# A change to a kernel

A Trainium2 kernel in raw Bass. Each change is traced through the code before it is run; then its result is given, and at the end why.

## The inputs

From the reference program:

~~~python
kernel_name = 'mk_perceiver_d1_seqx_r4_9c2898'
~~~

The reference program's inputs, by name, type and shape:

~~~text
x: float32 [16, 64, 1024]
ctx_4096: float32 [16, 1024, 1024]
L0_xattn_x1_scale: float32 [1]
L0_xattn_x1_zp: float32 [1]
L0_xattn_x2_scale: float32 [1]
L0_xattn_x2_zp: float32 [1]
L0_attn_Wqkv: float32 [1024, 1088]
L0_attn_Wo: float32 [1024, 1024]
L0_ffn_weight: float32 [1024, 1024]
L0_ffn_bias: float32 [1024]
L0_ffn_gate_w: float32 [8, 1024]
L0_ffn_in_channel_scale: float32 [8, 1024]
L0_ffn_out_channel_scale: float32 [8, 1024]
~~~

## The kernel

This version passes the check below. Parts that the changes do not touch are left out, as marked.

~~~python
from contextlib import ExitStack
import numpy as np
import concourse.bass as bass
from concourse import mybir
F32 = mybir.dt.float32
F16 = mybir.dt.float16
BF16 = mybir.dt.bfloat16
FP8 = mybir.dt.float8e4
I16 = mybir.dt.int16
I32 = mybir.dt.int32
ALU = mybir.AluOpType
ACT = mybir.ActivationFunctionType
AX = mybir.AxisListType
P = 128
B, S, H = 16, 64, 1024
TILES = B * S // P
NH, D = 32, 32
NQKV = NH * D + 2 * D
KT = H // P
E = 8
HALF = 512
EPS = 1e-5
NEG_INF = -1e30
SCALE = float(D) ** -0.5
C_W, C_LN, C_ATT, C_XS = 256.0, 1024.0, 16.0, 16.0
FILL = 4
ITEMS = 8
RING = 4
UNITS = 66
def alibi_table():
    base = 2.0 ** (-2.0 ** (-(np.log2(NH) - 3)))
    slopes = (base ** np.arange(1, NH + 1, dtype=np.float64)).astype(np.float32)
    pos = np.arange(S, dtype=np.float32)
    d = pos[None, :] - pos[:, None]
    t = slopes.reshape(4, 2, 4).transpose(1, 0, 2)[:, None, :, :, None] * d[None, :, None, None, :]
    t = np.where(d[None, :, None, None, :] <= 0, t, np.float32(NEG_INF))
    return np.ascontiguousarray(t.reshape(P, NH // 2 * S).astype(np.float32))
class Step:
    T_ORDER = [("M", "PT00"), ("M", "PT01"), ("M", "PT10"), ("M", "PT11"), ("M", "Ta0"), ("M", "Ta1"),
               ("F", "T10"), ("F", "T11"), ("M", "T20"), ("M", "T21"), ("F", "Tk"), ("M", "rl"),
               ("F", "Tq0"), ("N", "T0"), ("F", "Tq1"), ("M", "rT"), ("M", "is0"), ("M", "is1")]
    def __init__(self, i, j, offset, used):
        self.i, self.j, self.offset, self.used = i, j, offset, used
        fixed = isinstance(i, int)
        self.next = not fixed or i + 1 < TILES
        self.front = not fixed or 0 <= i < TILES
        self.middle = not fixed or 1 <= i <= TILES
        self.back = not fixed or i >= 2
        has = {"N": self.next, "F": self.front, "M": self.middle}
        self.names = [n for r, n in self.T_ORDER if has[r]]
    def parity(self, ahead=0):
        return (self.offset + ahead) % 2
    def pair(self, ahead=0):
        return self.j + (self.offset + ahead) // 2
    def is_step(self, *steps):
        return isinstance(self.i, int) and self.i in steps
    def bank(self, name):
        return (self.used[0] + self.names.index(name)) % 2
    def turn(self, name):
        return (self.used[0] + self.names.index(name)) // 2 + self.used[1]
    def last_bank(self, back):
        return (self.used[0] + 1 + back) % 2
    def turns_before(self, bank):
        return (self.used[0] + 1 - bank) // 2 + self.used[1]
def plain_step(i):
    n = 0
    for k in range(-1, i):
        has = {"N": k + 1 < TILES, "F": 0 <= k < TILES, "M": 1 <= k <= TILES}
        n += sum(has[r] for r, _ in Step.T_ORDER)
    return Step(i, 0, i, (n, 0))
def loop_step(j, offset):
    first, per = plain_step(1).used[0], len(Step.T_ORDER) // 2
    return Step(j * 2 + offset, j, offset, (first, (j * 2 + (offset - 1)) * per))
class Chain:
    def __init__(self, e, sem, per_round):
        self.e, self.sem, self.per_round = e, sem, per_round
        self.n, self.rounds = 0, 0
    def link(self, ins):
        ins.then_inc(self.sem, 1)
        self.n += 1
        self.e.wait_ge(self.sem, self.rounds + self.n)
def run_steps(e, first_half, second_half, chain=None):
    second_half(plain_step(-1))
    for i in range(FILL):
        first_half(plain_step(i))
        second_half(plain_step(i)) if i < FILL - 1 else None
    rounds = (TILES - FILL) // 2
    start = chain.n if chain else 0
    with e.Fori(0, rounds) as j:
        if chain:
            chain.rounds = j * chain.per_round
        for u in range(2):
            second_half(loop_step(j, FILL - 1 + u))
            first_half(loop_step(j, FILL + u))
        if chain:
            assert chain.n - start == chain.per_round, chain.n - start
    if chain:
        chain.n, chain.rounds = start + rounds * chain.per_round, 0
    for i in range(TILES - 1, TILES + 2):
        second_half(plain_step(i))
        if i < TILES + 1:
            first_half(plain_step(i + 1))
def at_least(e, sem, value):
    if not isinstance(value, int) or value > 0:
        e.wait_ge(sem, value)
def build(nc, x, context, s1_in, z1_in, s2_in, z2_in, wqkv, wo, w_t, bias, gate_t, in_scale,
          out_scale, alibi, part_mask, out):
    ctx = ExitStack()
    with ctx:
        def sb(name, shape, dt):
            return ctx.enter_context(nc.sbuf_tensor(name, shape, dt))
        def sem(name):
            return ctx.enter_context(nc.semaphore(name))
# ... lines 114 to 136 left out
        X = [sb(f"X{k}", [P, H], F32) for k in range(2)]
        XN = sb("XN", [P, H], F32)
        X2 = sb("X2", [P, H], F32)
        XL = sb("XL", [P, H], F32)
# ... lines 141 to 151 left out
        PT = [sb(f"PT_{p}", [P, 2, HALF], F16) for p in ("hi", "lo")]
# ... lines 153 to 162 left out
        rstack = sb("rstack", [P, 4, E], F16)
        rT = sb("rT", [4 * E, P], F16)
        C = ctx.enter_context(nc.psum_tensor("C", [P, 2, HALF], F32))
        T = ctx.enter_context(nc.psum_tensor("T", [P, 2, HALF], F32))
        R = ctx.enter_context(nc.psum_tensor("R", [P, 4, HALF], F32))
# ... lines 168 to 198 left out
        s_sc = sem("s_sc")
        s_stt = sem("s_stt")
        s_mx = sem("s_mx")
        s_sub = [sem(f"s_sub{b}") for b in range(2)]
        s_exp = sem("s_exp")
# ... lines 204 to 214 left out
        s_rl = sem("s_rl")
        s_nmx = sem("s_nmx")
        s_rexp = sem("s_rexp")
        s_rst = sem("s_rst")
        s_rT = sem("s_rT")
        s_is = sem("s_is")
        s_xs = sem("s_xs")
        s_xshi = sem("s_xshi")
        s_os = sem("s_os")
        s_ose = sem("s_ose")
        s_ffn = sem("s_ffn")
        s_fe = sem("s_fe")
        s_y = sem("s_y")
        s_free = [sem(f"s_free{k}") for k in range(2)]
        s_dve = sem("s_dve")
        s_step = sem("s_step")
        s_pool = sem("s_pool")
        x_v = x.rearrange("b s h -> (b s) h").rearrange("(t p) h -> t p h", p=P)
        out_v = out.rearrange("b s h -> (b s) h").rearrange("(t p) h -> t p h", p=P)
        ctx_v = context.rearrange("b (p k) n -> b p (k n)", k=KT)
        wqkv_v = wqkv.rearrange("(k p) n -> p k n", p=P)
        wo_v = wo.rearrange("(k p) n -> p k n", p=P)
        wt_v = w_t.rearrange("(k p) n -> p k n", p=P)
        pieces = {0: [("qkv", k) for k in range(KT)],
                  1: [("wo", k) for k in range(KT // 2)] + [("ffn", k) for k in range(KT // 2)]}
        def uses(t, c):
            more = 0 if isinstance(t, int) and t == 0 else 2 if isinstance(t, int) and t == 1 else 4
            return t * 2 + (c // RING + more)
        def subtract_max(e, s, h, b):
            rows = Pr[:, b, h * HALF:(h + 1) * HALF].rearrange("p (g k) -> p g k", k=S)
            e.wait_ge(s_mx, (s.i - 1) * 4 + 2 * h + b + 1)
            e.tensor_tensor(rows, rows, mx[:, b, 8 * h:8 * h + 8].unsqueeze(2).broadcast_to([P, 8, S]),
                            ALU.subtract).then_inc(s_sub[b], 1)
        def attT_half(part, h):
            return attT[part][:, 4 * h:4 * h + 4, :].rearrange("p g (b t) -> p b g t", b=2)
        in_raw = X2[0:4 * E, :]
        out_raw = ln2T[0:4 * E, :, :].rearrange("p k t -> p (k t)")
        block = ctx.enter_context(nc.Block())
        @block.sync
        def _(e):
            def load_piece(slot, use, dst, src):
                at_least(e, s_rf[slot], use)
                e.dma_start(dst, src).then_inc(s_ld[slot], 16)
            e.dma_start(quant[:, 0:1], s1_in.rearrange("(o c) -> o c", o=1).broadcast_to([P, 1]))\
                .then_inc(s_quant, 16)
            e.dma_start(quant[:, 1:2], z1_in.rearrange("(o c) -> o c", o=1).broadcast_to([P, 1]))\
                .then_inc(s_quant, 16)
            e.dma_start(quant[:, 2:3], s2_in.rearrange("(o c) -> o c", o=1).broadcast_to([P, 1]))\
                .then_inc(s_quant, 16)
            e.dma_start(quant[:, 3:4], z2_in.rearrange("(o c) -> o c", o=1).broadcast_to([P, 1]))\
                .then_inc(s_quant, 16)
            def first_half(s):
                if not s.front:
                    return
                if s.is_step(1):
                    e.dma_start(bias_sb[:, :], bias.rearrange("(o n) -> o n", o=1)
                                .broadcast_to([P, H])).then_inc(s_bias, 16)
                for c in range(ITEMS):
                    pair, b = divmod(c, 2)
                    src = ctx_v[bass.ds(s.i * 2 + b, 1), :, pair * 2 * H:(pair + 1) * 2 * H]
                    load_piece(c % RING, uses(s.i, c), ring[:, c % RING, :],
                               src.rearrange("o p n -> (o p) n"))
                if s.is_step(*pieces):
                    for n, (kind, k) in enumerate(pieces[s.i]):
                        slot = n % RING
                        if kind == "qkv":
                            dst, src = ring[:, slot, 0:NQKV], wqkv_v[:, k, :]
                        else:
                            dst = ring[:, slot, :].rearrange("p (k n) -> p k n", k=2)
                            src = (wo_v if kind == "wo" else wt_v)[:, 2 * k:2 * k + 2, :]
                        load_piece(slot, uses(s.i, ITEMS - 1) + 1 + n // RING, dst, src)
                if s.is_step(0):
                    for dst, src in ((alibi_sb[:, :], alibi), (mask_sb[:, :], part_mask),
                                     (gate_sb[:, :, :], gate_t.rearrange("(k p) e -> p k e", p=P))):
                        e.dma_start(dst, src).then_inc(s_const, 16)
                    for dst, src in ((in_raw, in_scale), (out_raw, out_scale)):
                        for k in range(4):
                            e.dma_start(dst[k * E:(k + 1) * E, :], src).then_inc(s_const, 16)
            run_steps(e, first_half, lambda s: None)
            e.wait_ge(s_out, 16 * TILES)
        ALL_CONST = 16 * (3 + 8)
        @block.gpsimd
        def _(e):
            chain = Chain(e, s_pool, 12)
            link = chain.link
            e.memset(rs[:, 3:4], 0.0).then_inc(s_warm, 1)
            for m in (ident, ident_b, ident_h):
                link(e.memset(m[:, :], 0.0))
                link(e.affine_select(out=m[:, :], in_=m[:, :], compare_op=ALU.not_equal,
                                     fill=1.0, base=0, pattern=[[-1, P]], channel_multiplier=1))
            for m in (*kbd, *vbd):
                link(e.memset(m[:, :, :], 0.0))
            for h in range(2):
                link(e.memset(vbd[0][h * S:(h + 1) * S, :, 2 * D + h:2 * D + h + 1], 1.0))
            for k, value in enumerate((-0.5, EPS, 1.0, C_LN)):
                link(e.memset(consts[:, k:k + 1], value))
            e.nop().then_inc(s_init, 1)
            def inv_std(k, t, factor):
                e.wait_ge(s_st[k], t + 1)
                link(e.tensor_tensor(rstd[k][:, 0:1], mv[k][:, 1:2], consts[:, 1:2], ALU.add))
                link(e.tensor_tensor(rstd[k][:, 1:2], rstd[k][:, 0:1], consts[:, 0:1], ALU.pow))
                e.tensor_tensor(rstd[k][:, 2:3], rstd[k][:, 1:2], consts[:, factor:factor + 1],
                                ALU.mult).then_inc(s_rstd[k], 1)
            def first_half(s):
                if s.middle:
                    subtract_max(e, s, 0, 1)
                    subtract_max(e, s, 1, 1)
                for n in range(2):
                    if s.back:
                        cols = slice(n * HALF, (n + 1) * HALF)
                        e.wait_ge(s_fe, (s.i - 2) * 2 + n + 1)
                        if n == 0:
                            e.wait_ge(s_x2b, s.i - 1)
                        e.tensor_tensor(X2[:, cols], X2[:, cols], XL[:, cols], ALU.add).then_inc(s_y, 1)
            def second_half(s):
                if s.front:
                    inv_std(1, s.i, 3)
                if s.next:
                    inv_std(0, s.i + 1, 2)
                if s.middle:
                    inv_std(2, s.i - 1, 2)
                if s.middle:
                    if s.is_step(1):
                        e.wait_ge(s_bias, 16)
                    e.wait_ge(s_xl2, s.i)
                    e.tensor_tensor(X2[:, :], X2[:, :], bias_sb[:, :], ALU.add).then_inc(s_x2b, 1)
                if s.next:
                    e.wait_ge(s_row, s.i + 2)
                    at_least(e, s_x2, s.i * 2)
                    e.tensor_tensor(X[s.parity(1)][:, :], XN[:, :], rowsum[:, 1:2].broadcast_to([P, H]), ALU.add)\
                        .then_inc(s_xc, 1)
            run_steps(e, first_half, second_half, chain)
        @block.scalar
        def _(e):
            def hi_part(dst, src, scale, done):
                e.activation(dst, src, ACT.Identity, scale=scale).then_inc(done, 1)
            def load_x(s):
                at_least(e, s_xc, s.i + 1)
                e.dma_start(XN[:, :], x_v[bass.ds(s.i + 1, 1)].rearrange("o p h -> (o p) h"))\
                    .then_inc(s_x, 16)
            def conv(t, c):
                slot, use = c % RING, uses(t, c)
                e.wait_ge(s_ld[slot], (use + 1) * 16)
                at_least(e, s_clip, t * ITEMS + c - 1)
                e.activation(i16[:, c % 2, :], ring[:, slot, :], ACT.Identity, scale=qR2,
                             bias=qZ2s).then_inc(s_rf[slot], 1)
            def weights(s, wanted, first=0, count=KT):
                for n, (kind, k) in enumerate(pieces[s.i]):
                    slot = n % RING
                    if kind != wanted or not first <= k < first + count:
                        continue
                    e.wait_ge(s_ld[slot], (uses(s.i, ITEMS - 1) + 2 + n // RING) * 16)
                    if kind == "qkv":
                        dst, src, f, sc = Wqkv[0][:, k, :], ring[:, slot, 0:NQKV], ACT.Identity, C_W
                    else:
                        src = ring[:, slot, :].rearrange("p (k n) -> p k n", k=2)
                        dst = (Wo[0] if kind == "wo" else sgn)[:, 2 * k:2 * k + 2, :]
                        f, sc = (ACT.Identity, C_W) if kind == "wo" else (ACT.Sign, 1.0)
                    if kind == "ffn":
                        e.activation(dst, src, f, scale=sc, saturate=False).then_inc(s_rf[slot], 1)
                    else:
                        e.activation(dst, src, f, scale=sc).then_inc(s_whi, 1)
# ... lines 377 to 404 left out
            def t1_hi(s, c):
                e.wait_ge(s_T1, s.i * 2 + c + 1)
                if c == 0:
                    at_least(e, s_ffn, (s.i - 1) * 2)
                hi_part(T16[0][:, 4 * c:4 * c + 4, :].rearrange("p k t -> p (k t)"),
                        T[:, s.bank(f"T1{c}"), :], 1.0, s_t1hi)
            dq = 1.0 / (C_W * C_LN)
            def q_copy(s, n):
                e.wait_ge(s_qkv, s.i * 3 + n + 2)
                e.activation(q_sb[:, n * HALF:(n + 1) * HALF], R[:, 2 + n, :], ACT.Identity,
                             scale=dq).then_inc(s_q, 1)
# ... lines 416 to 427 left out
            def t2_copy(s, c):
                m = s.i - 1
                e.wait_ge(s_T2, m * 2 + c + 1)
                hi_part(ln2T[:, 4 * c:4 * c + 4, :].rearrange("p k t -> p (k t)"),
                        T[:, s.bank(f"T2{c}"), :], 1.0, s_free[s.bank(f"T2{c}")])
            def q_hi(s, c):
                e.wait_ge(s_Tq, s.i * 3 + (c + 1) % 3 + 1)
                if c == 2:
                    at_least(e, s_sc, s.i * 4)
                if c < 2:
                    hi_part(qT[0][:, :, 4 * c:4 * c + 4, :].rearrange("p b g t -> p g b t"),
                            T[:, s.bank(f"Tq{c}"), :].rearrange("p (g b t) -> p g b t", b=2, t=S),
                            1.0, s_qhi)
                else:
                    for j in range(4):
                        last = e.activation(kbd[0][32 * j:32 * j + 32, :, S * j:S * j + S],
                                            T[32 * j:32 * j + 32, s.bank("Tk"), 0:P]
                                            .rearrange("p (b k) -> p b k", b=2), ACT.Identity)
                    last.then_inc(s_qhi, 1)
            def t0_copy(s):
                bank = s.bank("T0")
                e.wait_ge(s_T0, s.i + 2)
                at_least(e, s_ctx, s.i * 4 + 4)
                e.activation(aT[:, :, :].rearrange("p k t -> p (k t)"), T[:, bank, :].bitcast(BF16),
                             ACT.Identity).then_inc(s_free[bank], 1)
            def router_exp(s):
                m = s.i - 1
                e.wait_ge(s_nmx, m + 1)
                e.activation(rt[:, E:2 * E], rt[:, 0:E], ACT.Exp, bias=rs[:, 0:1]).then_inc(s_rexp, 1)
            def rt_copy(s):
                m = s.i - 1
                e.wait_ge(s_rT, m + 1)
                at_least(e, s_os, m)
                hi_part(rT[:, :], T[0:4 * E, s.bank("rT"), :].bitcast(F16)[:, 0:P], 1.0,
                        s_free[s.bank("rT")])
            def xs_hi(s, c):
                m = s.i - 1
                e.wait_ge(s_xs, m * 2 + c + 1)
                if c == 0 and s.front:
                    e.wait_ge(s_qkv, s.i * 3 + 3)
                if c == 0 and not s.front:
                    e.wait_ge(s_ffn, m * 2)
                hi_part(T16[0][:, 4 * c:4 * c + 4, :], ln2T[:, 4 * c:4 * c + 4, :], 1.0, s_xshi)
            def prepare_scales():
                e.wait_ge(s_const, ALL_CONST)
                e.activation(insc[:, :], in_raw, ACT.Identity).then_inc(s_prepa, 1)
                e.activation(outsc[:, :], out_raw, ACT.Identity).then_inc(s_prepa, 1)
# ... lines 475 to 478 left out
            def first_half(s):
                f, m, b = s.front, s.middle, s.back
                if f:
                    conv(s.i, 6)
                if b:
                    outscale_copy(s)
                if m:
                    exp(s, 0, 0)
                    exp(s, 0, 1)
                    pt_hi(s, 0, 0)
                    pt_hi(s, 0, 1)
            def second_half(s):
                f, m, b, n = s.front, s.middle, s.back, s.next
                if n and not s.is_step(-1):
                    load_x(s)
                if m:
                    exp(s, 1, 0)
                    exp(s, 1, 1)
                    pt_hi(s, 1, 0)
                    pt_hi(s, 1, 1)
                if f:
                    conv(s.i, 7)
                if m:
                    ta_hi(s, 0)
                if s.is_step(1):
                    weights(s, "wo", 0, 2)
                if m:
                    ta_hi(s, 1)
                if s.is_step(1):
                    weights(s, "wo", 2, 2)
                if b:
                    store(s)
                late = s.is_step(1)
                usual = n and not s.is_step(0, 1)
                if usual:
                    conv(s.i + 1, 0)
                    conv(s.i + 1, 1)
                if usual and f:
                    conv(s.i + 1, 2)
                if s.is_step(0):
                    weights(s, "qkv", 0, KT // 2)
                if f:
                    t1_hi(s, 0)
                    t1_hi(s, 1)
                if s.is_step(0):
                    weights(s, "qkv", KT // 2)
                    conv(s.i + 1, 0)
                    conv(s.i + 1, 1)
                    conv(s.i + 1, 2)
                if f:
                    kv_copy(s)
                if late:
                    weights(s, "ffn")
                if s.is_step(-1):
                    conv(s.i + 1, 2)
                if usual:
                    conv(s.i + 1, 3)
                if usual and f:
                    conv(s.i + 1, 4)
                if f:
                    q_copy(s, 0)
                if m:
                    t2_copy(s, 0)
                    t2_copy(s, 1)
                if f:
                    q_hi(s, 2)
                if usual and f:
                    conv(s.i + 1, 5)
                if m:
                    router_exp(s)
                if f:
                    q_hi(s, 0)
                if n:
                    t0_copy(s)
                if s.is_step(-1):
                    conv(s.i + 1, 4)
                    conv(s.i + 1, 5)
                if f:
                    q_copy(s, 1)
                if s.is_step(0):
                    conv(s.i + 1, 3)
                if late:
                    conv(s.i + 1, 0)
                    conv(s.i + 1, 1)
                if f:
                    q_hi(s, 1)
                if s.is_step(0):
                    conv(s.i + 1, 4)
                    conv(s.i + 1, 5)
                    prepare_scales()
                if m:
                    rt_copy(s)
                if late:
                    conv(s.i + 1, 2)
                if m:
                    xs_hi(s, 0)
                    xs_hi(s, 1)
                if late:
                    conv(s.i + 1, 3)
                    conv(s.i + 1, 4)
                    conv(s.i + 1, 5)
            run_steps(e, first_half, second_half)
        @block.vector
        def _(e):
            chain = Chain(e, s_dve, 2 * LINKS)
            link = chain.link
            def lo_part(dst, src, hi, scale, done):
                if scale == 1.0:
                    e.tensor_tensor(dst, src, hi, ALU.subtract).then_inc(done, 1)
                else:
                    e.scalar_tensor_tensor(dst, src, scale, hi, ALU.mult, ALU.subtract)\
                        .then_inc(done, 1)
            e.wait_ge(s_quant, 4 * 16)
            link(e.reciprocal(qR2, qS2))
            link(e.tensor_scalar(qZ2s, qZ2, -128.0, None, ALU.add))
            e.tensor_tensor(qS12, qS1, qS2, ALU.mult).then_inc(s_prep, 1)
            e.wait_ge(s_prep, 1)
            link(e.reciprocal(qR1, qS1))
            link(e.tensor_scalar(zi32[:, :], qZ1, 0.0, 255.0, ALU.max, ALU.min))
            link(e.tensor_copy(qZi, zi32[:, :]))
            link(e.tensor_tensor(qF, qZi, qZ1, ALU.subtract))
            link(e.tensor_scalar(zflag[:, :], qF, 0.0, None, ALU.not_equal))
            link(e.scalar_tensor_tensor(qC, qZ2s, -1.0, qS12, ALU.mult, ALU.mult))
            link(e.tensor_scalar(qKf, qF, float(H), None, ALU.mult))
            link(e.tensor_copy(zfrac[:, 0, :], qF.broadcast_to([P, S])))
            link(e.tensor_tensor(qT1, qF, zfrac[:, 0, 0:1], ALU.subtract))
            link(e.tensor_copy(zfrac[:, 1, :], qT1.broadcast_to([P, S])))
# ... lines 606 to 608 left out
            def prepare_scales():
                for k, (raw, sc) in enumerate(((in_raw, insc), (out_raw, outsc))):
                    e.wait_ge(s_prepa, k + 1)
                    link(e.tensor_tensor(raw, raw, sc[:, :], ALU.subtract))
                    link(e.tensor_scalar(raw, raw, mask_sb[:, 1:2], None, ALU.mult))
                    ins = e.scalar_tensor_tensor(sc[:, :], sc[:, :], mask_sb[:, 0:1], raw,
                                                 ALU.mult, ALU.add)
                    ins.then_inc(s_prep, 1)
            def weights(s, first=0, count=KT):
                for n, (kind, k) in enumerate(pieces[s.i]):
                    slot = n % RING
                    if kind == "ffn" or not first <= k < first + count:
                        continue
                    e.wait_ge(s_whi, {0: 0, 1: KT}[s.i] + n + 1)
                    if kind == "qkv":
                        hi, lo, src = Wqkv[0][:, k, :], Wqkv[1][:, k, :], ring[:, slot, 0:NQKV]
                    else:
                        hi, lo = (w[:, 2 * k:2 * k + 2, :] for w in Wo)
                        src = ring[:, slot, :].rearrange("p (k n) -> p k n", k=2)
                    lo_part(lo, src, hi, C_W, s_rf[slot])
# ... lines 629 to 656 left out
            def stats0(s):
                e.wait_ge(s_x, (s.i + 2) * 16)
                stats(0, XN, lambda h: None)
            def clip(t, c):
                slot = c % RING
                e.wait_ge(s_rf[slot], uses(t, c) + 1)
                at_least(e, s_ctx, t * 4 + c // 2 - 1)
                e.tensor_scalar(b16[:, slot, :, :].rearrange("p k n -> p (k n)"), i16[:, c % 2, :],
                                -128.0, 127.0, ALU.max, ALU.min).then_inc(s_clip, 1)
# ... lines 666 to 687 left out
                        at = (slice(h * S, (h + 1) * S), b, slice(h * D, (h + 1) * D))
                        last = e.scalar_tensor_tensor(vbd[1][at], C[b * S:(b + 1) * S, 0, D:2 * D],
                                                      1.0 / (C_W * C_LN), vbd[0][at],
                                                      ALU.mult, ALU.subtract)
                last.then_inc(s_v, 1)
            def q_lo(s, c):
                e.wait_ge(s_qhi, s.i * 3 + (c + 1) % 3 + 1)
                if c < 2:
                    bank = s.bank(f"Tq{c}")
                    hi, lo = (t[:, :, 4 * c:4 * c + 4, :].rearrange("p b g t -> p g b t") for t in qT)
                    lo_part(lo, T[:, bank, :].rearrange("p (g b t) -> p g b t", b=2, t=S), hi, 1.0,
                            s_free[bank])
                else:
                    bank = s.bank("Tk")
                    for j in range(4):
                        at = (slice(32 * j, 32 * j + 32), slice(None), slice(S * j, S * j + S))
                        last = e.tensor_tensor(kbd[1][at], T[32 * j:32 * j + 32, bank, 0:P]
                                               .rearrange("p (b k) -> p b k", b=2), kbd[0][at],
                                               ALU.subtract)
                    last.then_inc(s_free[bank], 1)
            def scores_in(t, h, b):
                e.wait_ge(s_sc, t * 4 + 2 * h + b + 1)
                if isinstance(t, int) and t == 0:
                    e.wait_ge(s_const, ALL_CONST)
                at_least(e, s_PT, t * 4)
                cols = slice(h * HALF, (h + 1) * HALF)
                e.scalar_tensor_tensor(Pr[:, b, cols], R[:, 2 * b + h, :], SCALE, alibi_sb[:, cols],
                                       ALU.mult, ALU.add).then_inc(s_stt, 1)
            def row_max(s, h, b):
                e.wait_ge(s_stt, (s.i - 1) * 4 + 2 * h + b + 1)
                e.tensor_reduce(mx[:, b, 8 * h:8 * h + 8], Pr[:, b, h * HALF:(h + 1) * HALF]
                                .rearrange("p (g k) -> p g k", k=S), AX.X, ALU.max).then_inc(s_mx, 1)
            def pt_lo(s, h, b):
                bank = s.bank(f"PT{h}{b}")
                e.wait_ge(s_pthi, (s.i - 1) * 4 + 2 * h + b + 1)
                lo_part(PT[1][:, b, :], T[:, bank, :], PT[0][:, b, :], 1.0, s_free[bank])
            def attn_rows(s, h, b):
                n = (s.i - 1) * 4 + 2 * h + b
                e.wait_ge(s_pv, n + 1)
                at_least(e, s_an, n)
                u = R[:, 2 * b + h, 0:4 * UNITS].rearrange("p (u w) -> p u w", w=UNITS)
                link(e.reciprocal(rcp[:, :, :], u[:, :, 2 * D:UNITS]))
                o = tok[:, (2 * b + h) * 256:(2 * b + h + 1) * 256]
                e.tensor_tensor(o.rearrange("p (u h d) -> p u h d", u=4, h=2),
                                u[:, :, 0:2 * D].rearrange("p u (h d) -> p u h d", h=2),
                                rcp[:, :, :].unsqueeze(3).broadcast_to([P, 4, 2, D]),
                                ALU.mult).then_inc(s_an, 1)
            def ta_lo(s, h):
                bank = s.bank(f"Ta{h}")
                e.wait_ge(s_tahi, (s.i - 1) * 2 + h + 1)
                for b in range(2):
                    last = e.scalar_tensor_tensor(
                        attT_half(1, h)[:, b, :, :],
                        T[:, bank, b * 256:(b + 1) * 256].rearrange("p (g t) -> p g t", t=S),
                        C_ATT, attT_half(0, h)[:, b, :, :], ALU.mult, ALU.subtract)
                last.then_inc(s_free[bank], 1)
            def x2(s, n):
                m = s.i - 1
# ... lines 746 to 751 left out
            def stats2(s):
                stats(2, X2, lambda h: e.wait_ge(s_x2, (s.i - 1) * 2 + h + 1))
# ... lines 754 to 769 left out
                link(e.tensor_reduce(rs[:, 1:2], rt[:, E:2 * E], AX.X, ALU.add))
                link(e.reciprocal(rs[:, 2:3], rs[:, 1:2]))
                link(e.tensor_scalar(rt[:, 2 * E:3 * E], rt[:, E:2 * E], rs[:, 2:3], None, ALU.mult))
                at_least(e, s_rT, m)
                r2 = rt[:, 2 * E:3 * E].unsqueeze(1).broadcast_to([P, 2, E])
                link(e.tensor_copy(rstack[:, 0:2, :], r2))
                e.tensor_tensor(rstack[:, 2:4, :], r2, rstack[:, 0:2, :], ALU.subtract)\
                    .then_inc(s_rst, 1)
            def xs(s, c):
                m, bank, sl = s.i - 1, s.bank(f"is{c}"), slice(4 * c, 4 * c + 4)
                e.wait_ge(s_is, m * 2 + c + 1)
                rows = ln2T[:, sl, :].rearrange("p k t -> p (k t)")
                e.scalar_tensor_tensor(rows, T[:, bank, :], C_XS, rows, ALU.mult, ALU.mult)\
                    .then_inc(s_xs, 1)
            def xs_lo(s, c):
                m, bank, sl = s.i - 1, s.bank(f"is{c}"), slice(4 * c, 4 * c + 4)
                e.wait_ge(s_xshi, m * 2 + c + 1)
                lo_part(T16[1][:, sl, :], ln2T[:, sl, :], T16[0][:, sl, :], 1.0, s_free[bank])
            def result(s, n):
                t = s.i - 2
                cols = slice(n * HALF, (n + 1) * HALF)
                e.wait_ge(s_ose, t + 1)
                e.wait_ge(s_ffn, t * 2 + n + 1)
                e.scalar_tensor_tensor(XL[:, cols], R[:, 2 + n, :], 1.0 / C_XS, XL[:, cols],
                                       ALU.mult, ALU.mult).then_inc(s_fe, 1)
            def first_half(s):
                f, m, b = s.front, s.middle, s.back
                if m:
                    row_max(s, 0, 0)
                    subtract_max(e, s, 0, 0)
                    row_max(s, 0, 1)
                    scores_in(s.i - 1, 1, 1)
                    row_max(s, 1, 0)
                    subtract_max(e, s, 1, 0)
                    pt_lo(s, 0, 0)
                    row_max(s, 1, 1)
                    pt_lo(s, 0, 1)
                if b:
                    result(s, 0)
                if m:
                    attn_rows(s, 0, 0)
                    attn_rows(s, 0, 1)
                if m:
                    pt_lo(s, 1, 0)
                    pt_lo(s, 1, 1)
                if b:
                    result(s, 1)
                if f:
                    clip(s.i, 6)
                if m:
                    ta_lo(s, 0)
                if f:
                    clip(s.i, 7)
                if m:
                    attn_rows(s, 1, 0)
                    attn_rows(s, 1, 1)
            def second_half(s):
                f, m, n = s.front, s.middle, s.next
                late = s.is_step(1)
                if s.is_step(-1):
                    stats0(s)
                    norm0(s)
                    clip(0, 0)
                if f:
                    x1(s)
                if s.is_step(0, 1):
                    weights(s, 0, 2)
                if m:
                    ta_lo(s, 1)
                if f:
                    norm1(s)
                if s.is_step(0, 1):
                    weights(s, 2, 2)
                if n and not s.is_step(-1):
                    stats0(s)
                if n and not s.is_step(-1, 0, 1):
                    clip(s.i + 1, 0)
                if m:
                    x2(s, 0)
                if n and not s.is_step(-1, 0, 1):
                    clip(s.i + 1, 1)
                if f:
                    t1_lo(s, 0)
                    t1_lo(s, 1)
                if s.is_step(0):
                    weights(s, 4, 4)
                    norm0(s)
                    clip(s.i + 1, 0)
                if s.is_step(-1, 0):
                    clip(s.i + 1, 1)
                if m:
                    x2(s, 1)
                    stats2(s)
                if s.is_step(0):
                    clip(s.i + 1, 2)
                if f:
                    v_lo(s)
                def second_norm():
                    if m:
                        norm2(s)
                def third_clip():
                    if not late:
                        clip(s.i + 1, 2)
                if s.is_step(-1):
                    third_clip()
                elif n and not s.is_step(0):
                    norm0(s, (second_norm, third_clip))
                else:
                    second_norm()
                if n and not s.is_step(0, 1):
                    clip(s.i + 1, 3)
                if f:
                    q_lo(s, 2)
                if m:
                    router_max(s)
                    router_probs(s)
                if f:
                    q_lo(s, 0)
                if s.is_step(0):
                    clip(s.i + 1, 3)
                if late:
                    clip(s.i + 1, 0)
                    clip(s.i + 1, 1)
                if n and not late:
                    clip(s.i + 1, 4)
                    clip(s.i + 1, 5)
                if f:
                    q_lo(s, 1)
                    scores_in(s.i, 0, 0)
                    scores_in(s.i, 0, 1)
                if s.is_step(0):
                    prepare_scales()
                if late:
                    clip(s.i + 1, 2)
                if m:
                    xs(s, 0)
                    xs(s, 1)
                    xs_lo(s, 0)
                    xs_lo(s, 1)
                if late:
                    clip(s.i + 1, 3)
                if f:
                    scores_in(s.i, 1, 0)
                if late:
                    clip(s.i + 1, 4)
                    clip(s.i + 1, 5)
            run_steps(e, first_half, second_half, chain)
        @block.tensor
        def _(e):
            e.wait_ge(s_init, 1)
            e.wait_ge(s_prep, 2)
            uneven = e.alloc_register("uneven")
            e.reg_load(uneven, zflag[0:1, 0:1])
            low, high = range(KT // 2), range(KT // 2, KT)
            def k_low(ks):
                return ks[0] == 0
            def bank_for(s, name):
                bank = s.bank(name)
                at_least(e, s_free[bank], s.turn(name))
                return bank
            def emptied(s, name):
                e.wait_ge(s_free[s.bank(name)], s.turn(name) + 1)
            def split_product(dst, lhs, rhs, first, last):
                e.matmul(dst, lhs[0], rhs[0], start=first, stop=False)
                e.matmul(dst, lhs[0], rhs[1], start=False, stop=False)
                return e.matmul(dst, lhs[1], rhs[0], start=False, stop=last)
            def t0(s):
                bank = bank_for(s, "T0")
                e.wait_ge(s_a, s.i + 2)
                rows = a16[:, :].rearrange("p (c k) -> p k c", k=KT)
                for k in range(KT):
                    last = e.transpose(T[:, bank, :].bitcast(BF16)[:, k * P:(k + 1) * P],
                                       rows[:, k, :], ident_b[:, :])
                last.then_inc(s_T0, 1)
            def context(t, pair, s=None):
                if pair == 0:
                    emptied(s, "T0")
                    at_least(e, s_q, (t - 1) * 3 + 1)
                    at_least(e, s_v, t)
                e.wait_ge(s_clip, t * ITEMS + (2 * pair + 2))
                def products(k, lhs, first, last):
                    for n in range(2):
                        for b in range(2):
                            ins = e.matmul(C[b * S:(b + 1) * S, n, :], lhs(b),
                                           b16[:, (2 * pair + b) % RING, k, n * HALF:(n + 1) * HALF],
                                           start=first, stop=last)
                    return ins
                def rows(k):
                    return lambda b: aT[:, 2 * pair + k, b * S:(b + 1) * S]
                products(0, rows(0), pair == 0, False)
                with e.If_ne(uneven, 0):
                    for k in range(2):
                        for part in range(3):
                            products(k, lambda b: zfrac[:, part, :], False, False)
                products(1, rows(1), False, pair == 3).then_inc(s_ctx, 1)
# ... lines 965 to 974 left out
            def qkv(s, n, ks=range(KT)):
                if n == 2 and k_low(ks):
                    emptied(s, "T10")
                    emptied(s, "T11")
                    e.wait_ge(s_x1, s.i + 1)
                if n == 0 and k_low(ks):
                    at_least(e, s_an, s.i * 4)
                dst = (R[:, 2, :], R[:, 3, :], C[:, 0, 0:2 * D])[n]
                cols = slice(n * HALF, min((n + 1) * HALF, NQKV))
                for k in ks:
                    if s.is_step(0) and n == 2:
                        e.wait_ge(s_rf[k % RING], 3 + k // RING)
                    last = split_product(dst, [t[:, k, :] for t in T16], [w[:, k, cols] for w in Wqkv],
                                         k == 0, k == KT - 1)
                if ks[-1] == KT - 1:
                    last.then_inc(s_qkv, 1)
            def tq(s, c):
                e.wait_ge(s_q, s.i * 3 + (c + 1) % 3 + 1)
                if c < 2:
                    transposes(s, f"Tq{c}", [q_sb[:, g * P:(g + 1) * P] for g in range(4 * c, 4 * c + 4)],
                               s_Tq)
                else:
                    transposes(s, "Tk", [q_sb[:, H:H + P]], s_Tq)
            def scores(s, h, b):
                if h == 0 and b == 0:
                    emptied(s, "Tk")
                    emptied(s, "Tq0")
                    at_least(e, s_x2, s.i * 2)
                if h == 1 and b == 0:
                    emptied(s, "Tq1")
                for half in range(2):
                    pair = 2 * h + half
                    lhs = [t[:, b, 2 * pair:2 * pair + 2, :].rearrange("p g t -> p (g t)") for t in qT]
                    last = split_product(R[:, 2 * b + h, half * 256:(half + 1) * 256],
                                         lhs, [k[:, b, :] for k in kbd], True, True)
                last.then_inc(s_sc, 1)
            def pt(s, h, b):
                m = s.i - 1
                e.wait_ge(s_exp, m * 4 + 2 * h + b + 1)
                if h == 0 and b == 1:
                    e.wait_ge(s_stt, m * 4 + 4)
                at = 4 * h * P
                transposes(s, f"PT{h}{b}", [Pr[:, b, at + n * P:at + (n + 1) * P] for n in range(4)],
                           s_PT)
            def pv(s, h, b):
                m = s.i - 1
                emptied(s, f"PT{h}{b}")
                if h == 0 and b == 0:
# ... lines 1023 to 1025 left out
                    else:
                        e.wait_ge(s_stt, m * 4 + 4)
                if b == 1 and s.back:
                    e.wait_ge(s_fe, (m - 1) * 2 + h + 1)
# ... lines 1030 to 1038 left out
            def project(s, n, ks):
                if k_low(ks) and n == 0:
                    emptied(s, "Ta0")
                if k_low(ks) and n == 1:
                    e.wait_ge(s_an, (s.i - 1) * 4 + 3)
                if not k_low(ks) and n == 0:
                    emptied(s, "Ta1")
                for k in ks:
# ... lines 1047 to 1067 left out
            def router_t(s):
                bank = bank_for(s, "rT")
                e.wait_ge(s_rst, s.i)
                e.transpose(T[0:4 * E, bank, :].bitcast(F16)[:, 0:P],
                            rstack[:, :, :].rearrange("p a e -> p (a e)"), ident_h[:, :])\
                    .then_inc(s_rT, 1)
            def inscale(s, c):
                bank = bank_for(s, f"is{c}")
                if c == 0:
                    emptied(s, "rT")
                    if s.is_step(1):
                        e.wait_ge(s_prep, 4)
                for k in range(4):
                    at = (4 * c + k) * P
                    last = e.matmul(T[:, bank, k * P:(k + 1) * P], insc[:, at:at + P], rT[:, :],
                                    start=True, stop=True)
                last.then_inc(s_is, 1)
            def outscale(s, n):
                bank = s.last_bank(1 - n)
                e.wait_ge(s_free[bank], s.turns_before(bank))
                if s.middle:
                    e.wait_ge(s_stt, (s.i - 1) * 4 + 2 + n)
                elif n == 0:
                    e.wait_ge(s_x2, TILES * 2)
                ins = e.matmul(R[:, n, :], rT[:, :], outsc[:, n * HALF:(n + 1) * HALF],
                               start=True, stop=True)
                if n == 1:
# ... lines 1095 to 1103 left out
            def first_half(s):
                f, m, b = s.front, s.middle, s.back
                if b:
                    outscale(s, 0)
                    ffn(s, 0, low)
                    outscale(s, 1)
                    ffn(s, 0, high)
                if m:
                    pt(s, 0, 0)
                    pt(s, 0, 1)
                if b:
                    ffn(s, 1, low)
                if m:
                    pv(s, 0, 0)
                    pv(s, 0, 1)
                    pt(s, 1, 0)
                    pt(s, 1, 1)
                if b:
                    ffn(s, 1, high)
                if m:
                    ta(s, 0)
                    pv(s, 1, 0)
                if f:
                    context(s.i, 2)
                if m:
                    pv(s, 1, 1)
                if f:
                    context(s.i, 3)
                if m:
                    project(s, 0, low)
                    ta(s, 1)
                    project(s, 1, low)
                    project(s, 0, high)
            def second_half(s):
                f, m, n = s.front, s.middle, s.next
                if f:
                    t1(s)
                if m:
                    project(s, 1, high)
                if s.is_step(0):
                    for k in range(KT):
                        for c in (2, 0, 1):
                            qkv(s, c, [k])
                elif f:
                    qkv(s, 2)
                    qkv(s, 0)
                if m:
                    t2(s)
                if f:
                    if not s.is_step(0):
                        qkv(s, 1, low[:1])
                    tq(s, 2)
                    if not s.is_step(0):
                        qkv(s, 1, low[1:])
                if m:
                    router(s)
                if f:
                    tq(s, 0)
                if n:
                    t0(s)
                if f and not s.is_step(0):
                    qkv(s, 1, high[:2])
                    if s.is_step(1):
                        qkv(s, 1, high[2:])
                if n:
                    context(s.i + 1, 0, s)
                if f and not s.is_step(0, 1):
                    qkv(s, 1, high[2:])
                if f:
                    tq(s, 1)
                if m:
                    router_t(s)
                if f:
                    scores(s, 0, 0)
                    scores(s, 0, 1)
                if m:
                    inscale(s, 0)
                    inscale(s, 1)
                if f:
                    scores(s, 1, 0)
                    scores(s, 1, 1)
                if n:
                    context(s.i + 1, 1)
            run_steps(e, first_half, second_half)
LINKS = 17
_INS = ["x", "ctx_4096", "L0_xattn_x1_scale", "L0_xattn_x1_zp", "L0_xattn_x2_scale",
        "L0_xattn_x2_zp", "L0_attn_Wqkv", "L0_attn_Wo", "L0_ffn_weight", "L0_ffn_bias",
        "L0_ffn_gate_w", "L0_ffn_in_channel_scale", "L0_ffn_out_channel_scale"]
def kernel(**inputs):
    import concourse.bacc as bacc
    from concourse.bass_utils import run_bass_kernel_spmd
    arrays = {n: np.asarray(inputs[n]) for n in _INS}
    for n in ("L0_ffn_weight", "L0_ffn_gate_w"):
        arrays[n] = arrays[n].T
    arrays["alibi"] = alibi_table()
    high = (np.arange(4 * E) // E % 2 == 0).astype(np.float32)
    arrays["part_mask"] = np.stack([high, 1 - high], axis=1)
    arrays = {n: np.ascontiguousarray(a) for n, a in arrays.items()}
    nc = bacc.Bacc("TRN2", target_bir_lowering=False, num_devices=1)
    args = [nc.dram_tensor(n, a.shape, mybir.dt.from_np(a.dtype), kind="ExternalInput").ap()
            for n, a in arrays.items()]
    out = nc.dram_tensor("out", (B, S, H), F32, kind="ExternalOutput").ap()
    build(nc, *args, out)
    r = run_bass_kernel_spmd(nc, [arrays], core_ids=[0])
    return r.results[0]["out"]
~~~

## The check

Each version is built for the chip and then run in the instruction-level simulator with its race detector on. The run must end, and the outputs must be finite and agree with the reference within bounds. A version can fail by a data race, a semaphore race, a deadlock, NaN or inf, wrong values, a read of memory that it has not written, or a refusal by the build. The simulator fills memory that was never written with NaN and refuses most reads of bytes that still belong to an earlier tile.

## Change 1, to the kernel above

~~~diff
--- before.py
+++ after.py
@@ -38,7 +38,7 @@
 class Step:
     T_ORDER = [("M", "PT00"), ("M", "PT01"), ("M", "PT10"), ("M", "PT11"), ("M", "Ta0"), ("M", "Ta1"),
                ("F", "T10"), ("F", "T11"), ("M", "T20"), ("M", "T21"), ("F", "Tk"), ("M", "rl"),
-               ("F", "Tq0"), ("N", "T0"), ("F", "Tq1"), ("M", "rT"), ("M", "is0"), ("M", "is1")]
+               ("F", "Tq0"), ("N", "T0"), ("M", "rT"), ("F", "Tq1"), ("M", "is0"), ("M", "is1")]
     def __init__(self, i, j, offset, used):
         self.i, self.j, self.offset, self.used = i, j, offset, used
         fixed = isinstance(i, int)
@@ -240,9 +240,9 @@
         def uses(t, c):
             more = 0 if isinstance(t, int) and t == 0 else 2 if isinstance(t, int) and t == 1 else 4
             return t * 2 + (c // RING + more)
-        def subtract_max(e, s, h, b):
+        def subtract_max(e, t, h, b):
             rows = Pr[:, b, h * HALF:(h + 1) * HALF].rearrange("p (g k) -> p g k", k=S)
-            e.wait_ge(s_mx, (s.i - 1) * 4 + 2 * h + b + 1)
+            e.wait_ge(s_mx, t * 4 + 2 * h + b + 1)
             e.tensor_tensor(rows, rows, mx[:, b, 8 * h:8 * h + 8].unsqueeze(2).broadcast_to([P, 8, S]),
                             ALU.subtract).then_inc(s_sub[b], 1)
         def attT_half(part, h):
@@ -317,8 +317,8 @@
                                 ALU.mult).then_inc(s_rstd[k], 1)
             def first_half(s):
                 if s.middle:
-                    subtract_max(e, s, 0, 1)
-                    subtract_max(e, s, 1, 1)
+                    subtract_max(e, s.i - 1, 0, 1)
+                    subtract_max(e, s.i - 1, 1, 1)
                 for n in range(2):
                     if s.back:
                         cols = slice(n * HALF, (n + 1) * HALF)
@@ -513,13 +513,13 @@
                 if usual:
                     conv(s.i + 1, 0)
                     conv(s.i + 1, 1)
+                if s.is_step(0):
+                    weights(s, "qkv", 0, KT // 2)
+                if f:
+                    t1_hi(s, 0)
+                    t1_hi(s, 1)
                 if usual and f:
                     conv(s.i + 1, 2)
-                if s.is_step(0):
-                    weights(s, "qkv", 0, KT // 2)
-                if f:
-                    t1_hi(s, 0)
-                    t1_hi(s, 1)
                 if s.is_step(0):
                     weights(s, "qkv", KT // 2)
                     conv(s.i + 1, 0)
@@ -533,16 +533,15 @@
                     conv(s.i + 1, 2)
                 if usual:
                     conv(s.i + 1, 3)
+                if f:
+                    q_copy(s, 0)
+                if m:
+                    t2_copy(s, 0)
+                    t2_copy(s, 1)
+                if f:
+                    q_hi(s, 2)
                 if usual and f:
                     conv(s.i + 1, 4)
-                if f:
-                    q_copy(s, 0)
-                if m:
-                    t2_copy(s, 0)
-                    t2_copy(s, 1)
-                if f:
-                    q_hi(s, 2)
-                if usual and f:
                     conv(s.i + 1, 5)
                 if m:
                     router_exp(s)
@@ -560,7 +559,7 @@
                 if late:
                     conv(s.i + 1, 0)
                     conv(s.i + 1, 1)
-                if f:
+                if f and not m:
                     q_hi(s, 1)
                 if s.is_step(0):
                     conv(s.i + 1, 4)
@@ -568,6 +567,8 @@
                     prepare_scales()
                 if m:
                     rt_copy(s)
+                if f and m:
+                    q_hi(s, 1)
                 if late:
                     conv(s.i + 1, 2)
                 if m:
@@ -713,8 +714,8 @@
                 cols = slice(h * HALF, (h + 1) * HALF)
                 e.scalar_tensor_tensor(Pr[:, b, cols], R[:, 2 * b + h, :], SCALE, alibi_sb[:, cols],
                                        ALU.mult, ALU.add).then_inc(s_stt, 1)
-            def row_max(s, h, b):
-                e.wait_ge(s_stt, (s.i - 1) * 4 + 2 * h + b + 1)
+            def row_max(t, h, b):
+                e.wait_ge(s_stt, t * 4 + 2 * h + b + 1)
                 e.tensor_reduce(mx[:, b, 8 * h:8 * h + 8], Pr[:, b, h * HALF:(h + 1) * HALF]
                                 .rearrange("p (g k) -> p g k", k=S), AX.X, ALU.max).then_inc(s_mx, 1)
             def pt_lo(s, h, b):
@@ -795,14 +796,13 @@
             def first_half(s):
                 f, m, b = s.front, s.middle, s.back
                 if m:
-                    row_max(s, 0, 0)
-                    subtract_max(e, s, 0, 0)
-                    row_max(s, 0, 1)
+                    scores_in(s.i - 1, 1, 0)
+                    row_max(s.i - 1, 0, 1)
                     scores_in(s.i - 1, 1, 1)
-                    row_max(s, 1, 0)
-                    subtract_max(e, s, 1, 0)
+                    row_max(s.i - 1, 1, 0)
+                    subtract_max(e, s.i - 1, 1, 0)
                     pt_lo(s, 0, 0)
-                    row_max(s, 1, 1)
+                    row_max(s.i - 1, 1, 1)
                     pt_lo(s, 0, 1)
                 if b:
                     result(s, 0)
@@ -812,15 +812,14 @@
                 if m:
                     pt_lo(s, 1, 0)
                     pt_lo(s, 1, 1)
+                if f:
+                    clip(s.i, 6)
                 if b:
                     result(s, 1)
                 if f:
-                    clip(s.i, 6)
+                    clip(s.i, 7)
                 if m:
                     ta_lo(s, 0)
-                if f:
-                    clip(s.i, 7)
-                if m:
                     attn_rows(s, 1, 0)
                     attn_rows(s, 1, 1)
             def second_half(s):
@@ -894,23 +893,24 @@
                     clip(s.i + 1, 4)
                     clip(s.i + 1, 5)
                 if f:
+                    scores_in(s.i, 0, 0)
+                    row_max(s.i, 0, 0)
+                    scores_in(s.i, 0, 1)
                     q_lo(s, 1)
-                    scores_in(s.i, 0, 0)
-                    scores_in(s.i, 0, 1)
                 if s.is_step(0):
                     prepare_scales()
                 if late:
                     clip(s.i + 1, 2)
                 if m:
                     xs(s, 0)
+                if f:
+                    subtract_max(e, s.i, 0, 0)
+                if m:
                     xs(s, 1)
                     xs_lo(s, 0)
                     xs_lo(s, 1)
                 if late:
                     clip(s.i + 1, 3)
-                if f:
-                    scores_in(s.i, 1, 0)
-                if late:
                     clip(s.i + 1, 4)
                     clip(s.i + 1, 5)
             run_steps(e, first_half, second_half, chain)
@@ -1170,20 +1170,21 @@
                 if f and not s.is_step(0, 1):
                     qkv(s, 1, high[2:])
                 if f:
-                    tq(s, 1)
-                if m:
-                    router_t(s)
-                if f:
                     scores(s, 0, 0)
                     scores(s, 0, 1)
                 if m:
+                    router_t(s)
+                if f:
+                    tq(s, 1)
+                if m:
                     inscale(s, 0)
+                if n:
+                    context(s.i + 1, 1)
+                if m:
                     inscale(s, 1)
                 if f:
                     scores(s, 1, 0)
                     scores(s, 1, 1)
-                if n:
-                    context(s.i + 1, 1)
             run_steps(e, first_half, second_half)
 LINKS = 17
 _INS = ["x", "ctx_4096", "L0_xattn_x1_scale", "L0_xattn_x1_zp", "L0_xattn_x2_scale",
~~~

### Trace

1. Hunks in order.
   - `T_ORDER`: `rT` moves ahead of `Tq1`, altering indices 14 and 15, so T banks and turns on `s_free`.
   - `subtract_max` takes `t` instead of `s`; the wait on `s_mx` becomes `t * 4 + 2 * h + b + 1`.
   - Pool's `first_half` calls it with `s.i - 1`.
   - Scalar: `conv(s.i + 1, 2)` goes after `t1_hi`; `conv(.., 4)` goes after `q_hi(s, 2)`; with a middle stage, `q_hi(s, 1)` goes after `rt_copy`. Touches `ring`, `i16`, `s_rf`, `s_clip`.
   - Vector `row_max` takes `t`.
   - Vector `first_half`: begins with `scores_in(s.i - 1, 1, 0)`; `row_max` 00 and `subtract_max` 00 leave; clips 6 and 7 move earlier.
   - Vector `second_half`: `row_max` 00 between the two `scores_in`, `q_lo(s, 1)` after them, `subtract_max` 00 between `xs(s, 0)` and `xs(s, 1)`; `scores_in(.., 1, 0)` leaves.
   - Tensor `second_half`: `scores(0, *)` before `router_t`, then `tq(s, 1)`, `inscale(s, 0)`, `context(s.i + 1, 1)`, `inscale(s, 1)`, `scores(1, *)`.

2. T banks. A full step has 18 names; T0 is index 13, rT 14, Tq1 15, is0 16, is1 17. The PE issues T0, rT, Tq1, is0, is1, the same order. rT follows Tq0 (12) in its bank, and Tq1 follows T0 (13). Step 0 has T10, T11, Tk, Tq0, T0, Tq1, unaffected. Total 18 and the last two names are unchanged, so `last_bank` in `outscale` still names is0 and is1. The body of `transposes` is left out; the visible `bank_for` in `router_t` and `inscale` agrees with the order. Closed.

3. Do early `scores(0, *)` overwrite unread R banks? They write `R[:, 2 * b + h, :]`, banks 0 and 2. Bank 2 held the first q half, read by `q_copy(s, 0)`. `tq(s, 0)` waits `s_q` at `s.i * 3 + 2`, earlier on the PE queue, so that read has ended. Bank 0 is covered by `at_least(e, s_x2, s.i * 2)`. Among the scores, bank 3, read by `q_copy(s, 1)`, is written only by `scores(1, 1)`, behind `tq(s, 1)` with `s_q` at `s.i * 3 + 3`. The qT columns for h = 0 are groups 0 to 3, from Tq0, and `emptied(s, "Tq0")` guards them. No overwrite there.

4. Does delaying `scores_in(.., 1, 0)` expose R bank 1? `outscale(s, 1)` waits `s_stt` at `(s.i - 1) * 4 + 3`, which is this third `scores_in`. The `s_stt` order stays 00, 01, 10, 11. `pt(s, 0, 1)` waits for the fourth. Vector reaches them without needing those PE instructions. Closed by `e.wait_ge(s_stt, (s.i - 1) * 4 + 2 + n)`.

5. Moved `row_max` 00 and `subtract_max` 00. The `row_max` wait is `s_stt >= t*4 + 1`, met by the preceding `scores_in`; `subtract_max` waits `s_mx >= t*4 + 1`. `s_mx` order is still 00, 01, 10, 11. Could `mx[:, 0, 0:8]` be overwritten while the previous step reads it? `scores_in` waits `s_PT >= t*4`, and each PT follows an exp. The exp body is left out. Values agree; nothing further is concluded.

6. Scalar convs for a steady step, t = s.i + 1. `conv(t, 4)` waits `s_clip >= t*8 + 3`, clip 2; `conv(t, 5)` waits clip 3. Vector issues clip 3 before `q_lo(s, 2)`, and conv 3 stands ahead of `q_hi(s, 2)`. `conv(t, 2)` needs clip 0, which precedes `t1_lo` on Vector. These meet.

7. `q_hi(s, 1)` after `rt_copy`: the PE issues `router_t`, then `tq(s, 1)`. Vector runs `router_probs` before `q_lo(s, 1)`. The three orders agree. Step 0 keeps `q_hi` under `f and not m`, and its PE has no `router_t`.

8. Vector `first_half`: clip 7 now precedes `ta_lo(s, 0)`. conv 7 on Scalar precedes `ta_hi(s, 0)`, after `pt_hi(s, 1, *)`, whose transposes need only the earlier `pt_lo` frees. Clip 6 needs conv 6, first in Scalar's half. No cycle.

9. The `context(s.i + 1, 1)` move: is its clip always issued ahead of `xs(s, 1)`? The wait is `e.wait_ge(s_clip, t * ITEMS + (2 * pair + 2))`, so t*8 + 4, meaning clip 3 of tile t. In a steady step (s.i = 3, t = 4, value 36), clip 3 is issued before `q_lo(s, 2)`, well before any `xs`. In step 0 there is no `xs`. In step -1 there is no inscale.

10. Step 1, t = 2, value 20. `late` is true. The general clip-3 line is `if n and not s.is_step(0, 1)`, skipped; the `is_step(0)` one is skipped too. The only `clip(2, 3)` is under `if late:` after `xs(s, 0)`, `subtract_max`, `xs(s, 1)`, `xs_lo(s, 0)`, `xs_lo(s, 1)`. By then `s_clip` is 16 + 3 = 19, from clips 0, 1, 2.

11. Step 1 is a middle step with m = 0, so `xs(s, 1)` runs `e.wait_ge(s_is, m * 2 + c + 1)`, that is `s_is >= 2`. The second increment comes from `inscale(s, 1)`. On the PE this now stands after `context(2, 1)`. `s_is` is at 1 from `inscale(s, 0)`.

12. Follow the ring: the PE holds at `s_clip >= 20`; Vector holds at `s_is >= 2` before the clip that would make 20; `inscale(s, 1)` is behind the PE wait. Scalar offers no other route: `conv(2, 3)` in step 1 comes after `xs_hi(s, 1)`, which waits `s_xs >= 2`, the output of that same `xs(s, 1)`. The Trainium skill states that Vector and Scalar queues are strict FIFO and that the PE completes matmuls in program order, pulling ahead only LDWEIGHTS, so nothing jumps the waits. Before the change, `context(s.i + 1, 1)` came last, after both inscales, and the ring was open.

13. Is anything met earlier? Step 0's scores, `row_max` and `q_lo` trace without an overlap in steps 3 to 7. Step 1 is always a plain step, run by `for i in range(FILL)`, so the cycle is certain on every schedule and does not rest on a left-out body. The forecast is a hang in the second half of step 1: PE, Vector and Scalar wait on each other for ever.

Verdict before the run: it deadlocks (chance of passing: 3 in 100).

### Result

The version deadlocked.

~~~text
DeadlockException: Deadlock detected!
simulate(): machine quiescent with 19 timeline(s) still parked — deadlock:
  Core 0: PE waits for DVE, DVE waits for PE.
  The program has branches, so an instruction said to be still to come may never run.
  Core 0: PE is stuck at I-3497 (Matmult, ke
~~~

## Trying a fix

Step 12 found this ring: "PE waits for DVE, DVE waits for PE". The cut message names a Matmult, I-3497, likely `context(2, 1)` held at `s_clip >= 20`; Vector stands at `s_is >= 2`. Conv and clip 3 must both precede the second inscale's consumers.

~~~diff
--- before.py
+++ after.py
@@ -572,9 +572,9 @@
                 if late:
                     conv(s.i + 1, 2)
+                    conv(s.i + 1, 3)
                 if m:
                     xs_hi(s, 0)
                     xs_hi(s, 1)
                 if late:
-                    conv(s.i + 1, 3)
                     conv(s.i + 1, 4)
                     conv(s.i + 1, 5)
@@ -902,4 +902,5 @@
                 if late:
                     clip(s.i + 1, 2)
+                    clip(s.i + 1, 3)
                 if m:
                     xs(s, 0)
@@ -911,5 +912,4 @@
                     xs_lo(s, 1)
                 if late:
-                    clip(s.i + 1, 3)
                     clip(s.i + 1, 4)
                     clip(s.i + 1, 5)
~~~

In step 1, `conv(2, 3)` needs only `s_clip >= 18` and its load, and `clip(2, 3)` needs `s_ctx >= 8`; all are supplied before the inscales. `s_clip` then reaches 20 before `xs(s, 0)`, so the PE passes `context(2, 1)`. Both engines keep their item order and every count. The remaining risk is a second fault hidden by the hang, in the moved scores, maxima or T banks, or in a left-out body. Chance of passing: 86 in 100.

The patched version passed the check.

The run confirms that step 1 now passes and that the whole kernel meets the check; the patched version was not run on a chip. The patch cures the ring and keeps the PE order of change 1. It gives up having `xs` and `xs_hi` ahead of item 3 in step 1. "must both precede" holds only with that PE order: issuing `context` after `inscale(s, 1)` in step 1 would also do.

## Why change 1 failed

The deciding rule is that a wait holds everything behind it on its queue. It comes from the code and from the Trainium skill's in-order queues for Vector, Scalar and matmuls. A chip would hang too (not run); the skill lists unsatisfiable semaphore waits as a cause of hangs.

The earlier kernel has the same late clip, but its PE issues `context(s.i + 1, 1)` last, after both inscales.

The trace in hindsight. The forecast was right, and by the real cause. Steps 10 to 12 decided it, and their counts hold when recounted. The printed message shows that PE and DVE wait for each other, but names no semaphore. That the waits are those of `context(2, 1)` and `xs(s, 1)` follows from the code, and the patch that passed bears it out. Scalar's part, parked at `xs_hi(s, 1)`, also follows from the code. Step 8 says too much with "need only the earlier `pt_lo` frees": `pt` also waits on `s_exp`. The maxima and the Vector subtract of that half stand ahead of clip 7 on Vector, and `exp(s, 1, *)` stands ahead of `conv(s.i, 7)` on Scalar, so its finding of no cycle there is not upset. Step 3's bank 0 rests on `x2`, which is partly left out, and step 5's `mx` reuse partly on `exp`, which is wholly left out. The failing run stops in step 1, so it does not settle the steady-step checks of steps 3 to 6. The patched version keeps those changes and passed.

To carry over. When a wait-bearing block is moved earlier on one queue, check in each special-cased step, not only the steady one, that the instruction which raises its semaphore is not queued behind something the moved block now delays.
